# A change to a kernel

A Trainium2 kernel in raw Bass. Each change is traced through the code before it is run; then its result is given, and at the end why.

## The inputs

From the reference program:

~~~python
kernel_name = 'mk_macaron_d2_jaxref_r8_692c98'
~~~

The reference program's inputs, by name, type and shape:

~~~text
L0_attn_x: float32 [4, 1024, 128]
L0_attn_Wi: float32 [128, 128]
L0_attn_bi: float32 [128]
L0_attn_Wh: float32 [128, 128]
L0_attn_bh: float32 [128]
L0_ffn_w_up: float32 [512, 128]
L0_ffn_w_down: float32 [128, 512]
L1_attn_guidance_trajectories: float32 [64, 128]
L1_ffn_attn_mask: bool [512, 512]
L1_ffn_Wg: float32 [128, 16]
L1_ffn_Wq: float32 [16, 128, 64]
L1_ffn_bq: float32 [16, 64]
L1_ffn_Wkv: float32 [16, 128, 128]
L1_ffn_bkv: float32 [16, 128]
L1_ffn_Wo: float32 [16, 64, 128]
L1_ffn_bo: float32 [128]
L1_ffn_ln_g: float32 [128]
L1_ffn_ln_b: float32 [128]
~~~

## The kernel

This version passes the check below. Parts that the changes do not touch are left out, as marked.

~~~python
import math
from contextlib import ExitStack
import concourse.bass as bass
from concourse import mybir
fp32 = mybir.dt.float32
fp16 = mybir.dt.float16
bf16 = mybir.dt.bfloat16
ALU = mybir.AluOpType
ACT = mybir.ActivationFunctionType
P = 128
BATCH = 4
TIME = 1024
D = 128
FF = 512
BLOCKS = FF // P
STEPS = P // BATCH
TILES = TIME * BATCH // P
GUIDES = 64
WINDOW = 8
LN_EPS = 1e-5
RMS_EPS = 1e-8
MAG_EPS = 1e-6
WSUM_EPS = 1e-8
# ... lines 24 to 31 stand in the diff
    with ctx:
        def sb(name, shape, dt=fp32):
            return ctx.enter_context(nc.sbuf_tensor(name, shape, dt))
# ... lines 35 to 39 left out
        up_w = sb("up_w", [P, FF], fp16)
# ... lines 41 to 43 left out
        wi_parts = sb("wi_parts", [P, 3, P], bf16)
# ... lines 45 to 48 left out
        id32 = sb("id32", [P, P])
# ... lines 50 to 53 left out
        half_g = sb("half_g", [P, D])
        half_b = sb("half_b", [P, D])
        guide_hat = sb("guide_hat", [P, 2, P], fp16)
# ... lines 57 to 82 left out
        F = {}
        for s in ("pre", "post"):
            F[s] = dict(
                bn=sb(s + "_bn", [P, 6]), mv=sb(s + "_mv", [P, 3]), sd=sb(s + "_sd", [P, 2]),
                den=sb(s + "_den", [P, 1]), scale=sb(s + "_scale", [P, 1]), xs=sb(s + "_xs", [P, D]),
                a_hi=sb(s + "_a_hi", [P, P], fp16), a_lo=sb(s + "_a_lo", [P, P], fp16),
# ... lines 89 to 92 left out
        ln_bn, ln_mv, ln_r = sb("ln_bn", [P, 6]), sb("ln_mv", [P, 3]), sb("ln_r", [P, 1])
        xn = sb("xn", [P, D])
        xn_hi, xn_lo = sb("xn_hi", [P, P], fp16), sb("xn_lo", [P, P], fp16)
        x1 = [sb(f"x1_{i}", [P, D]) for i in range(2)]
        x2 = [sb(f"x2_{i}", [P, D]) for i in range(2)]
# ... lines 98 to 107 stand in the diff
        diff = sb("diff", [P, D])
        sq_junk = sb("sq_junk", [P, D])
        mag2, mag, magc, irec, imag = (sb(n, [P, 1]) for n in ("mag2", "mag", "magc", "irec", "imag"))
        mw, c1, c2, rsum = (sb(n, [P, 1]) for n in ("mw", "c1", "c2", "rsum"))
        unit = sb("unit", [P, D])
        u_hi, u_lo = sb("u_hi", [P, P], fp16), sb("u_lo", [P, P], fp16)
        th, omt, rec, ex = (sb(n, [P, P]) for n in ("th", "omt", "rec", "ex"))
        ex_hi, ex_lo = sb("ex_hi", [P, P], fp16), sb("ex_lo", [P, P], fp16)
        vn, v = sb("vn", [P, D]), sb("v", [P, D + 1])
# ... lines 117 to 121 left out
        U = [bank("U0"), bank("U1")]
        ZP = bank("ZP")
        DN = bank("DN")
        TA = bank("TA")
        down_bank = {"pre": DN, "post": U[0]}
        T, A, T_pre = TA[:, 0:P], TA[:, 2 * P:2 * P + D + 1], DN[:, 0:P]
        S = {}
        for s in ("pre", "post"):
            for n in ("bn", "mv", "ve", "sd", "den", "scale", "xs", "xsT", "a_hi", "a_lo", "up0", "up1", "g0", "g1",
# ... lines 131 to 141 stand in the diff
                  "pconst", "bsplit", "biased", "ones16", "lnready", "pads", "passed_sp"):
            S[n] = sem(n)
        z_ready, h_ready, hlo_ready = S["z"], S["h"], S["hlo"]
        near_ready, zp_ready, guess_ready = S["near"], S["zp"], S["guess"]
        block = ctx.enter_context(nc.Block())
        def after(eng, name, n):
            if isinstance(n, int) and n <= 0:
                return
            eng.wait_ge(S[name], n)
        def tile_of(t):
            return X[:, bass.ds(t * D, D)]
        def stages(r, only=None):
            if only:
                return tuple(only == s for s in ("pre", "first", "traj", "last"))
            if isinstance(r, int):
# ... lines 157 to 173 stand in the diff
        def _(sp):
            def moves(r, par, k, only=None):
# ... lines 176 to 198 stand in the diff
            sp.dma_start(rbias1[:, 1, :], b_h).then_inc(S["in_b1"], 16)
            sp.dma_start(dmask[:], diag_mask).then_inc(S["in_mask"], 16)
            for c in range(4):
                lo, hi = max(c * TILES // 4, 1), (c + 1) * TILES // 4
                sp.dma_start(X[:, lo * D:hi * D].rearrange("p (n d) -> p n d", d=D),
                             x[lo * P:hi * P, :].rearrange("(n p) d -> p n d", p=P)).then_inc(S["in_x" if c else "in_x1"], 16)
                if c == 0:
                    sp.dma_start(id16[:], ident16).then_inc(S["in_i16"], 16)
                    sp.dma_start(g32[:], guides).then_inc(S["in_g"], 16)
                    sp.dma_start(half_g[:], ln_g.partition_broadcast(P)).then_inc(S["in_ln"], 16)
                    sp.dma_start(half_b[:], ln_b.partition_broadcast(P)).then_inc(S["in_ln"], 16)
            sp.dma_start(rbias[:, 0, :], b_i[0].partition_broadcast(P)).then_inc(S["in_b"], 16)
            sp.dma_start(rbias[:, 1, :], b_h[0].partition_broadcast(P)).then_inc(S["in_b"], 16)
            sp.dma_start(weps[:], window_eps).then_inc(S["in_c"], 16)
            sp.dma_start(wmats[:], window_mats).then_inc(S["in_c"], 16)
# ... lines 214 to 222 left out
        def _(pool):
# ... lines 224 to 229 left out
            def bias_parts():
# ... lines 231 to 240 left out
                pool.wait_ge(S["in_id"], 16)
                pool.wait_ge(S["bsplit"], 5)
                for row in range(3):
                    nc.gpsimd.tensor_tensor(bpart[:, row, :], bpart[:, row, :],
                                            id32[:, row:row + 1].to_broadcast([P, P]),
                                            ALU.mult).then_inc(S["bsplit"], 1)
                pool.wait_ge(S["bsplit"], 7)
                nc.gpsimd.tensor_tensor(bias_rows[:], bpart[:, 0, :], bpart[:, 1, :], ALU.add).then_inc(S["bsplit"], 1)
                pool.wait_ge(S["bsplit"], 9)
                nc.gpsimd.tensor_tensor(bias_rows[:], bias_rows[:], bpart[:, 2, :], ALU.add).then_inc(S["biased"], 1)
            def g_low(s, n, half):
# ... lines 252 to 254 left out
                nc.gpsimd.tensor_tensor(
                    f["g_parts"][:, b, 1, :], f["g"][:, half * 256:half * 256 + 256].rearrange("p (b c) -> p b c", b=2),
                    f["g_parts"][:, b, 0, :], ALU.subtract).then_inc(S[s + f"glo{half}"], 1)
            def root(dst, src, exponent, need, made, n):
                after(pool, need, n)
                nc.gpsimd.tensor_tensor(dst, src, exponent, ALU.pow).then_inc(S[made], 1)
# ... lines 261 to 287 stand in the diff
                    root(mag[:], mag2[:], p_half[:, 0:1], "mag2", "mag", n_b)
                if k == 14 and first:
# ... lines 290 to 305 stand in the diff
                if k == 22 and r == 0:
                    bias_parts()
                if k == 25 and first:
                    root(F["post"]["rms"][:], F["post"]["ss"][:], p_half[:, 0:1], "postss", "postrms", n_a)
                if k == 29 and first:
# ... lines 311 to 313 left out
                    nc.gpsimd.tensor_tensor(N1["xb"][:], x3[:], half_b[:], ALU.add).then_inc(S["n1xb"], 1)
# ... lines 315 to 324 left out
        def _(act):
            def step(r, par, k):
# ... lines 327 to 329 left out
                else:
                    act.wait_ge(z_ready, r * STEPS + k)
                nc.scalar.activation(HF[:, cols], Z[par][:, cols], ACT.Tanh).then_inc(h_ready, 1)
                nc.scalar.activation(h_near[par][:, cols], Z[par][:, cols], ACT.Tanh).then_inc(near_ready, 1)
            def foresee(r, par, k):
                cols = slice(BATCH * k, BATCH * k + BATCH)
                act.wait_ge(zp_ready, r * STEPS + (k + 1))
                nc.scalar.activation(guess[par][:, cols], ZP[:, cols], ACT.Tanh).then_inc(guess_ready, 1)
            def high(dst, src, need, made, n, scale=1.0):
                after(act, need, n)
                nc.scalar.activation(dst, src, ACT.Copy, scale=scale).then_inc(S[made], 1)
            def gelu_high(s, n, half):
                after(act, s + f"up{half}", n)
                nc.scalar.activation(F[s]["g_parts"][:, 2 * half:2 * half + 2, 0, :],
                                     U[half][:, 0:256].rearrange("p (b c) -> p b c", b=2), ACT.Gelu)
            def gelu_full(s, n, half):
                nc.scalar.activation(F[s]["g"][:, half * 256:half * 256 + 256], U[half][:, 0:256],
                                     ACT.Gelu).then_inc(S[s + f"g{half}"], 1)
# ... lines 348 to 354 stand in the diff
                if k == 8 and first:
                    high(F["post"]["a_hi"][:], T, "postxsT", "posta_hi", n_a)
                if k == 9 and pre:
                    gelu_full("pre", n_pre, 0)
                if k == 10 and pre:
# ... lines 360 to 382 stand in the diff
                    high(xn_hi[:], T, "xnT", "xnhi", n_pre)
                if k == 27 and traj:
                    high(ex_hi[:], ex[:], "ex", "exhi", n_b)
# ... lines 386 to 393 left out
            act.wait_ge(S["ones"], 1)
# ... lines 395 to 401 left out
        def _(dve):
            def step(r, par, k):
                cols = slice(BATCH * k, BATCH * k + BATCH)
                dve.wait_ge(h_ready, r * STEPS + (k + 1))
                nc.vector.tensor_tensor(h_lo[par][:, cols], HF[:, cols], guess[par][:, cols],
                                        ALU.subtract).then_inc(hlo_ready, 1)
            def stats(dst, src, made):
                nc.vector.bn_stats(dst, src).then_inc(S[made], 1)
            def aggr(dst, src, need, made, n):
                after(dve, need, n)
                nc.vector.bn_aggr(dst, src).then_inc(S[made], 1)
            def add_eps(mv, need, made, n):
                after(dve, need, n)
                nc.vector.tensor_scalar(mv[:, 2:3], mv[:, 1:2], LN_EPS, None, ALU.add).then_inc(S[made], 1)
            def double_norm_eps(mv, need, made, n):
                after(dve, need, n)
                nc.vector.tensor_scalar(mv[:, 2:3], mv[:, 1:2], 1.0 + LN_EPS, LN_EPS * LN_EPS,
                                        ALU.mult, ALU.add).then_inc(S[made], 1)
# ... lines 420 to 425 stand in the diff
            def ffn_den(s, n):
                f = F[s]
                after(dve, s + "sd", n)
                nc.vector.scalar_tensor_tensor(f["den"][:], f["sd"][:, 1:2], RMS_EPS, f["sd"][:, 0:1],
                                               ALU.mult, ALU.add).then_inc(S[s + "den"], 1)
# ... lines 431 to 434 left out
            def sum_squares(s, n):
                f = F[s]
                after(dve, s + "gram", n)
                nc.vector.scalar_tensor_tensor(f["junk"][:], down_bank[s][:, P:3 * P], 1.0, dmask[:], ALU.mult, ALU.mult,
                                               accum_out=f["ss"][:]).then_inc(S[s + "ss"], 1)
            def out_den(s, n):
                f = F[s]
                after(dve, s + "rms", n)
                nc.vector.tensor_scalar(f["rden"][:], f["rms"][:], 2.0 / math.sqrt(FF), 2.0 * RMS_EPS,
                                        ALU.mult, ALU.add).then_inc(S[s + "rden"], 1)
# ... lines 445 to 448 left out
            def ffn_out(s, n, dst, res):
                f = F[s]
                after(dve, s + "rs", n)
                nc.vector.scalar_tensor_tensor(dst, down_bank[s][:, 0:P], f["rs"][:], res, ALU.mult,
                                               ALU.add).then_inc(S[s + "y"], 1)
            def fill(r, par, k, only=None):
                pre, first, traj, last = stages(r, only)
                n_pre, n_a, n_b, n_c = r + 2, r, r - 1, r - 2
                fp, fa = F["pre"], F["post"]
                pa, pb, pc = 1 - par, par, 1 - par
                prepared = r + 2 < TILES
                if r < 0:
                    if k == 0:
                        stats(fp["bn"][:], tile_of(0), "prebn")
                    if k == 1:
                        aggr(fp["mv"][:, 0:2], fp["bn"][:], "prebn", "premv", 1)
                        add_eps(fp["mv"], "premv", "preve", 1)
                    if k == 3:
                        ffn_den("pre", 1)
# ... lines 468 to 473 stand in the diff
                    stats(fp["bn"][:], tile_of(r + 2), "prebn")
                    aggr(fp["mv"][:, 0:2], fp["bn"][:], "prebn", "premv", r + 3)
                    add_eps(fp["mv"], "premv", "preve", r + 3)
                if k == 29 and r < 0:
                    ffn_den("pre", r + 3)
# ... lines 479 to 485 stand in the diff
                    after(dve, "x2", n_a)
                    stats(fa["bn"][:], x2[pa][:], "postbn")
                if k == 2:
# ... lines 489 to 496 stand in the diff
                    if last:
                        after(dve, "win", n_c)
                        e_col = 1 if r == 3 else 0
# ... lines 500 to 563 stand in the diff
                    if prepared and r >= 0:
                        normalise(fp["xs"][:], tile_of(r + 2), fp["mv"], fp["scale"][:], "prescale", "prexs", r + 3)
# ... lines 566 to 572 stand in the diff
                    after(dve, "mw", n_b)
                    nc.vector.tensor_scalar(c1[:], mw[:], igscale[:], (1.0 - GUIDE) * LO, ALU.mult,
# ... lines 575 to 599 stand in the diff
                    half = (k - 22) // 2
                    c = slice(half * P // 2, (half + 1) * P // 2)
                    after(dve, "vn" if half else "omt", n_b)
# ... lines 603 to 614 stand in the diff
                                                       ALU.mult).then_inc(S["ex"], 1)
                if k == 27:
                    if first:
# ... lines 618 to 628 left out
                if k == 29:
                    if traj:
                        after(dve, "infl", n_b)
                        nc.vector.reciprocal(rsum[:], A[:, D:D + 1]).then_inc(S["rsum"], 1)
                    if first:
                        after(dve, "posty", n_a)
                        stats(N1["bn"][:], x3[:], "n1bn")
                    if traj:
                        after(dve, "rsum", n_b)
# ... lines 638 to 652 stand in the diff
                                                       ALU.add).then_inc(S["vlo"], 1)
            def turn(r, par, k):
                if r == -1:
# ... lines 656 to 666 left out
            def ternary_weights(w, i):
                dve.wait_ge(S["thr_sum"], i + 1)
                for sign in (0, 1):
                    nc.vector.tensor_scalar(thr[:, 2 * sign + i:2 * sign + i + 1], (A, HF)[i][:, 0:1],
                                            (0.5 - sign) / (FF * D), None, ALU.mult).then_inc(S["thr"], 1)
                dve.wait_ge(S["thr"], 2 * i + 2)
                nc.vector.tensor_scalar(wtmp[:, i, :], w32[:, i, :], thr[:, 2 + i:3 + i], None,
                                        ALU.is_lt).then_inc(S["below"], 1)
                dve.wait_ge(S["below"], i + 1)
                nc.vector.scalar_tensor_tensor(w[:], w32[:, i, :], thr[:, i:i + 1], wtmp[:, i, :], ALU.is_gt,
                                               ALU.subtract).then_inc(S["tern"], 1)
            def recurrent_weights():
                dve.wait_ge(S["in_b1"], 32)
                nc.vector.tensor_tensor(bias[:], rbias1[0:1, 0, :], rbias1[0:1, 1, :], ALU.add).then_inc(S["tern"], 1)
                dve.wait_ge(S["in_r"], 32)
                nc.vector.tensor_scalar(wh_low[:], rw32[:, 1, :], HALF_MAX, -HALF_MAX, ALU.min,
                                        ALU.max).then_inc(S["tern"], 1)
                for i, w in enumerate((wi_parts, wh_parts)):
                    nc.vector.tensor_copy(w[:, 0, :], rw32[:, i, :]).then_inc(S["split"], 1)
                for i, w in enumerate((wi_parts, wh_parts)):
                    dve.wait_ge(S["split"], 1 + i)
                    nc.vector.tensor_tensor(rtmp[:, i, :], rw32[:, i, :], w[:, 0, :],
                                            ALU.subtract).then_inc(S["split"], 1)
# ... lines 690 to 692 left out
                for i, w in enumerate((wi_parts, wh_parts)):
                    dve.wait_ge(S["split"], 5 + i)
                    nc.vector.tensor_tensor(w[:, 2, :], rtmp[:, i, :], w[:, 1, :], ALU.subtract).then_inc(S["tern"], 1)
            def first_tile(k):
                if k == 0:
                    dve.wait_ge(S["in_x0"], 16)
# ... lines 699 to 707 stand in the diff
                    recurrent_weights()
                if k == 16:
                    dve.wait_ge(S["in_mask"], 16)
            def prepare_guides(k):
# ... lines 712 to 714 left out
                if k == 10:
                    dve.wait_ge(S["in_g"], 16)
                    dve.wait_ge(S["pads"], 2)
                    nc.vector.tensor_tensor(gwork[:], g32[:], g32[:], ALU.mult).then_inc(S["gprep"], 1)
# ... lines 719 to 723 left out
                if k == 13:
                    dve.wait_ge(S["in_ln"], 32)
                    nc.vector.tensor_scalar(half_g[:], half_g[:], 0.5, None, ALU.mult).then_inc(S["lnready"], 1)
                    nc.vector.tensor_scalar(half_b[:], half_b[:], 0.5, None, ALU.mult).then_inc(S["lnready"], 1)
# ... lines 728 to 769 left out
        def _(pe):
            def mm(dst, stationary, moving, start, stop):
                return nc.tensor.matmul(dst, stationary, moving, start=start, stop=stop, skip_group_check=True)
# ... lines 773 to 787 left out
            def ahead_step(r, par, k):
                cols = slice(BATCH * k, BATCH * k + BATCH)
                side, last = before(par, k)
# ... lines 791 to 795 left out
            def low_step(r, par, k):
                cols = slice(BATCH * k, BATCH * k + BATCH)
                side, last = before(par, k)
# ... lines 799 to 803 left out
            def up(s, n, i):
                b, part = i // 2, i % 2
                if s == "post" and i == 4:
                    after(pe, "preg1", min(n + 2, TILES))
                if i == 0:
                    after(pe, s + "a_lo", n)
                a = F[s]["a_lo" if part else "a_hi"]
                last = mm(U[b // 2][:, (b % 2) * P:(b % 2) * P + P], up_w[:, b * P:b * P + P], a[:], part == 0,
                          part == 1)
                if i in (3, 7):
                    last.then_inc(S[s + f"up{i // 4}"], 1)
            def down(s, n, i):
                b, part = i // 2, i % 2
                if i in (0, 4):
                    after(pe, s + f"glo{i // 4}", n)
                mm(down_bank[s][:, 0:P], F[s]["g_parts"][:, b, part, :], down_w[:, b * D:b * D + D], i == 0, i == 7)
            def gram(s, b):
                g = F[s]["g_parts"]
                last = mm(down_bank[s][:, P:3 * P], g[:, b, 0, :], g[:, b, :, :].rearrange("p a c -> p (a c)"),
# ... lines 823 to 829 stand in the diff
                mm(Z[1 - par][:, 0:P], bias_rows[:], ones16[:], True, False)
# ... lines 831 to 840 stand in the diff
            def fill(r, par, k, only=None):
                pre, first, traj, last = stages(r, only)
                pa, pb, pc = 1 - par, par, 1 - par
                if k == 0 and first:
# ... lines 845 to 847 left out
                    mm(DN[:, 0:P], h_lo[pa][:], id16[:], False, True).then_inc(S["hT"], 1)
                if k == 1 and last:
                    after(pe, "vlo", r - 2)
                    whole = r == 3
                    mm(A, wmats[:, 4 if whole else 0, :], v_hi[pc][:], True, False)
                    done = mm(A, wmats[:, 5 if whole else 1, :], v_lo[pc][:], False, whole)
                    if not whole:
# ... lines 855 to 861 stand in the diff
                if k == 4 and pre and r > 0:
                    if r == 1:
# ... lines 864 to 877 stand in the diff
                    for i in range(4):
                        up("post", r, i)
                if k == 11 and pre:
# ... lines 881 to 885 left out
                if k == 13 and pre:
                    for i in range(4, 8):
                        down("pre", r + 2, i)
# ... lines 889 to 918 stand in the diff
                if k == 27 and pre:
                    input_product(r + 2, par, 4)
                if k == 28 and traj:
                    after(pe, "exlo", r - 1)
# ... lines 923 to 935 stand in the diff
                    pe.wait_ge(S["gprep"], 3)
                    nc.tensor.transpose(A[0:1, 0:GUIDES], gsm[:, 1:2], id32[0:GUIDES, 0:GUIDES]).then_inc(S["gpe"], 1)
                if r == 0 and k == 16:
                    pe.wait_ge(S["gprep"], 5)
                    mm(A[:, 64:65], ones32[0:1, :], gone[0:1, 1:2], True, True).then_inc(S["gpe"], 1)
                if r == 0 and k == 27:
                    pe.wait_ge(S["gprep"], 11)
                    pe.wait_ge(S["xnlo"], 2)
                    nc.tensor.transpose(A[:, 0:GUIDES], gwork[:], id32[0:GUIDES, 0:GUIDES]).then_inc(S["gpe"], 1)
            def turn(r, par, k):
# ... lines 946 to 952 left out
                    pe.wait_ge(S["in_c"], 32)
                if not opening and not (r == -1):
                    ahead_step(r, par, k)
# ... lines 956 to 962 stand in the diff
            for r, stage, k in after_recurrence():
                fill(r, r % 2, k, stage)
def window_constants():
# ... lines 966 to 968 left out
    for to in range(STEPS):
# ... lines 970 to 977 left out
        unit = 10 * max(w - 1, 1)
# ... lines 979 to 1019 left out
~~~

## The check

Each version is built for the chip and then run in the instruction-level simulator with its race detector on. The run must end, and the outputs must be finite and agree with the reference within bounds. A version can fail by a data race, a semaphore race, a deadlock, NaN or inf, wrong values, a read of memory that it has not written, or a refusal by the build. The simulator fills memory that was never written with NaN and refuses most reads of bytes that still belong to an earlier tile.

## Change 1, to the kernel above

~~~diff
--- before.py
+++ after.py
@@ -24,8 +24,6 @@
 GUIDE = 0.4
 HALF_MAX = 65504.0
 LO = 2048.0
-SHIFT_SLOT = 8
-TAIL_DELAY = 6
 def build(nc, x, wup_t, wdown_t, wi_t, wh_t, b_i, b_h, guides, ln_g, ln_b, ident32, ident16, diag_mask,
           window_mats, window_eps, out):
     ctx = ExitStack()
@@ -98,10 +96,10 @@
         x3 = sb("x3", [P, D])
         x4 = [sb(f"x4_{i}", [P, D]) for i in range(2)]
         x5 = sb("x5", [P, D])
-        N1 = dict(bn=sb("n1_bn", [P, 6]), mv=sb("n1_mv", [P, 3]), r=sb("n1_r", [P, 1]), u=sb("n1_u", [P, D]),
-                  ug=sb("n1_ug", [P, D]), xb=sb("n1_xb", [P, D]))
-        N2 = dict(bn=sb("n2_bn", [P, 6]), mv=sb("n2_mv", [P, 3]), r=sb("n2_r", [P, 1]), u=sb("n2_u", [P, D]),
-                  ug=sb("n2_ug", [P, D]), xb=sb("n2_xb", [P, D]))
+        N1 = dict(bn=sb("n1_bn", [P, 6]), mv=sb("n1_mv", [P, 3]), r=sb("n1_r", [P, 1]), t=sb("n1_t", [P, D]),
+                  xb=sb("n1_xb", [P, D]))
+        N2 = dict(bn=sb("n2_bn", [P, 6]), mv=sb("n2_mv", [P, 3]), r=sb("n2_r", [P, 1]), t=sb("n2_t", [P, D]),
+                  xb=sb("n2_xb", [P, D]))
         e_bn, e_mv, e_r = sb("e_bn", [P, 6]), sb("e_mv", [P, 3]), sb("e_r", [P, 1])
         emb = [sb(f"emb{i}", [P, D]) for i in range(2)]
         emb_before = sb("emb_before", [P, D])
@@ -131,11 +129,11 @@
                       "glo0", "glo1", "gram", "ss", "rms", "rden", "rs", "y"):
                 S[s + n] = sem(s + "_" + n)
         for n in ("lnbn", "lnmv", "lnve", "lnr", "xn", "xnT", "xnhi", "xnlo", "hT", "x2",
-                  "n1bn", "n1mv", "n1ve", "n1r", "n1u", "n1ug", "n1xb", "x4", "ebn", "emv", "eve", "er", "emb",
+                  "n1bn", "n1mv", "n1ve", "n1r", "n1t", "n1xb", "x4", "ebn", "emv", "eve", "er", "emb",
                   "shift", "diff", "mag2", "mag", "magc", "irec", "imag", "mw", "c1", "unit", "unitT",
                   "uhi", "ulo", "dots", "th", "omt", "rec0", "rec1", "ex", "exhi", "exlo", "infl", "rsum", "c2",
                   "vn", "v", "vhi", "vlo", "win", "wden", "wrec", "wscale", "x5", "n2bn", "n2mv", "n2ve", "n2r",
-                  "n2u", "n2ug", "n2xb", "x6",
+                  "n2t", "n2xb", "x6",
                   "z", "h", "near", "zp", "guess", "hlo", "xi", "xi16", "stored",
                   "in_x0", "in_x1", "in_x", "in_up", "in_down", "in_id", "in_mask", "in_r", "in_b1", "in_b", "in_g", "in_i16", "in_c", "in_ln",
                   "split", "abs", "thr_sum", "thr", "tern", "below", "gprep", "gps", "gpe", "ones",
@@ -157,17 +155,20 @@
                 return (r + 1 < TILES, 0 <= r - 1 < TILES, 0 <= r - 2 < TILES, 0 <= r - 3 < TILES)
             return True, True, True, True
         def after_recurrence():
+            def behind_first(k):
+                return k + (0 if k <= 10 else 6 if k <= 17 else 7 if k <= 19 else 8 if k <= 23 else 11 if k == 24 else 12)
             placed = [(k, TILES, "first", k) for k in range(STEPS)]
             for k in range(STEPS):
-                late = TAIL_DELAY if k > SHIFT_SLOT else 0
                 placed.append((k, TILES, "last", k))
-                placed.append((k + late, TILES, "traj", k))
-                placed.append((STEPS - 1 + TAIL_DELAY + k, TILES + 1, "last", k))
-                placed.append((STEPS - 1 + late + k, TILES + 1, "traj", k))
-                placed.append((2 * STEPS - 1 + TAIL_DELAY + k, TILES + 2, "last", k))
+                placed.append((behind_first(k), TILES, "traj", k))
+                placed.append((43 + k, TILES + 1, "last", k))
+                placed.append((k + (31 if k <= 10 else 29), TILES + 1, "traj", k))
+                placed.append((60 + k, TILES + 2, "last", k))
             rank = {(TILES, "first"): 0, (TILES, "last"): 1, (TILES, "traj"): 2, (TILES + 1, "last"): 3,
                     (TILES + 1, "traj"): 4, (TILES + 2, "last"): 5}
             return [(r, stage, k) for _, r, stage, k in sorted(placed, key=lambda e: (e[0], rank[e[1], e[2]]))]
+        def unit_bank(r):
+            return DN[:, 0:P] if r == TILES + 1 else T
         def pre_count(r):
             return min(r + 2, TILES) if isinstance(r, int) else r + 2
         @block.sync
@@ -176,23 +177,23 @@
                 _, _, traj, last = stages(r, only)
                 n_b, n_c = r - 1, r - 2
                 row, col = (r - 3) * P, (r - 3) * D
-                if k == 7 and traj:
+                if k == 6 and traj:
                     after(sp, "emb", n_b)
                     sp.dma_start(emb_before[BATCH:P, :], emb[par][0:P - BATCH, :]).then_inc(S["shift"], 16)
                     if r == 2:
                         sp.dma_start(emb_before[0:BATCH, :], emb[par][0:BATCH, :]).then_inc(S["shift"], 16)
-                if k == 13 and traj and r - 1 < TILES:
+                if k == 12 and traj and r - 1 < TILES:
                     after(sp, "diff", n_b)
                     sp.dma_start(emb_before[0:BATCH, :], emb[par][P - BATCH:P, :]).then_inc(S["shift"], 16)
-                if k == 14 and last:
+                if k == 10 and last:
                     after(sp, "x6", n_c)
                     sp.sem_inc(S["passed_sp"], 1)
                     sp.dma_start(out[bass.ds(row, P), :], X[:, bass.ds(col, D)]).then_inc(S["stored"], 16)
             sp.dma_start(X[:, 0:D], x[0:P, :]).then_inc(S["in_x0"], 16)
             sp.dma_start(w32[:, 0, :], wup_t).then_inc(S["in_up"], 16)
+            sp.dma_start(id32[:], ident32).then_inc(S["in_id"], 16)
             sp.dma_start(w32[:, 1, :].rearrange("p (b d) -> p b d", b=BLOCKS),
                          wdown_t.rearrange("(b p) d -> p b d", p=P)).then_inc(S["in_down"], 16)
-            sp.dma_start(id32[:], ident32).then_inc(S["in_id"], 16)
             sp.dma_start(rw32[:, 0, :], wi_t).then_inc(S["in_r"], 16)
             sp.dma_start(rw32[:, 1, :], wh_t).then_inc(S["in_r"], 16)
             sp.dma_start(rbias1[:, 0, :], b_i).then_inc(S["in_b1"], 16)
@@ -261,27 +262,21 @@
             def fill(r, par, k, only=None):
                 pre, first, traj, last = stages(r, only)
                 n_pre, n_a, n_b, n_c = r + 2, r, r - 1, r - 2
-                if k == (23 if r < 0 else 12) and r + 2 < TILES:
+                if k == (23 if r < 0 else 10) and r + 2 < TILES:
                     root(F["pre"]["sd"][:], F["pre"]["mv"][:, 1:3], p_half[:], "preve", "presd", r + 3)
-                if k == 0 and traj:
-                    after(pool, "n1u", n_b)
-                    nc.gpsimd.tensor_tensor(N1["ug"][:], N1["u"][:], half_g[:], ALU.mult).then_inc(S["n1ug"], 1)
                 if k == 1 and r < 0:
                     root(F["pre"]["sd"][:], F["pre"]["mv"][:, 1:3], p_half[:], "preve", "presd", n_pre)
                 if k == 3 and first:
                     root(F["post"]["sd"][:], F["post"]["mv"][:, 1:3], p_half[:], "postve", "postsd", n_a)
-                if k == 5 and traj:
+                if k == 4 and traj:
                     root(e_r[:], e_mv[:, 2:3], p_mhalf[:], "eve", "er", n_b)
-                if k == 6 and last:
+                if k == 5 and last:
                     after(pool, "x5", n_c)
                     nc.gpsimd.tensor_tensor(N2["xb"][:], x5[:], half_b[:], ALU.add).then_inc(S["n2xb"], 1)
-                if k == 8 and last:
+                if k == 7 and last:
                     root(N2["r"][:], N2["mv"][:, 2:3], p_mhalf[:], "n2ve", "n2r", n_c)
                 if k == 9 and pre:
                     g_low("pre", n_pre, 0)
-                if k == 10 and last:
-                    after(pool, "n2u", n_c)
-                    nc.gpsimd.tensor_tensor(N2["ug"][:], N2["u"][:], half_g[:], ALU.mult).then_inc(S["n2ug"], 1)
                 if k == 11 and pre:
                     g_low("pre", n_pre, 1)
                 if k == 13 and traj:
@@ -290,16 +285,15 @@
                     g_low("post", n_a, 0)
                 if k == 16 and r == 0:
                     root(gsm[:, 2:3], gsm[:, 0:1], p_half[0:GUIDES, 0:1], "gprep", "gps", 2)
+                if k == 16 and traj:
+                    after(pool, "unit", n_b)
+                    nc.gpsimd.tensor_tensor(vn[:], unit[:], c1[:].to_broadcast([P, D]), ALU.mult).then_inc(S["vn"], 1)
                 if k == 17:
-                    if traj:
-                        after(pool, "unit", n_b)
-                        nc.gpsimd.tensor_tensor(vn[:], unit[:], c1[:].to_broadcast([P, D]),
-                                                ALU.mult).then_inc(S["vn"], 1)
                     if pre:
                         root(F["pre"]["rms"][:], F["pre"]["ss"][:], p_half[:, 0:1], "press", "prerms", n_pre)
                 if k == 18 and r == 0:
                     root(gscale[:], gmax2[:], p_half[:, 0:1], "gprep", "gps", 6)
-                if k == 19 and first:
+                if k == 18 and first:
                     g_low("post", n_a, 1)
                 if k == 22 and pre:
                     root(ln_r[:], ln_mv[:, 2:3], p_mhalf[:], "lnve", "lnr", n_pre)
@@ -348,7 +342,7 @@
             def fill(r, par, k, only=None):
                 pre, first, traj, last = stages(r, only)
                 n_pre, n_a, n_b, n_c = r + 2, r, r - 1, r - 2
-                if k == 4 and pre:
+                if k == 3 and pre:
                     high(F["pre"]["a_hi"][:], T_pre, "prexsT", "prea_hi", n_pre)
                 if k == 7 and pre:
                     gelu_high("pre", n_pre, 0)
@@ -360,23 +354,23 @@
                     gelu_high("pre", n_pre, 1)
                 if k == 11 and pre:
                     gelu_full("pre", n_pre, 1)
-                if k == 12 and first:
-                    gelu_high("post", n_a, 0)
-                if k == 13 and traj:
+                if k == 12 and traj:
                     after(act, "diff", n_b)
                     nc.scalar.activation(sq_junk[:], diff[:], ACT.Square, accum_out=mag2[:]).then_inc(S["mag2"], 1)
+                if k == 13 and first:
+                    gelu_high("post", n_a, 0)
                 if k == 14 and first:
                     gelu_full("post", n_a, 0)
                 if k == 15 and traj:
                     after(act, "mag", n_b)
                     nc.scalar.activation(mw[:], mag[:], ACT.Tanh, scale=2.0).then_inc(S["mw"], 1)
-                if k == 17 and first:
+                if k == 16 and first:
                     gelu_high("post", n_a, 1)
-                if k == 18 and traj:
-                    high(u_hi[:], T, "unitT", "uhi", n_b)
-                if k == 19 and first:
+                if k == 17 and traj:
+                    high(u_hi[:], unit_bank(r), "unitT", "uhi", n_b)
+                if k == 18 and first:
                     gelu_full("post", n_a, 1)
-                if k == 21 and traj:
+                if k == 20 and traj:
                     after(act, "dots", n_b)
                     nc.scalar.activation(th[:], A[:, 0:P], ACT.Tanh).then_inc(S["th"], 1)
                 if k == 25 and pre:
@@ -420,6 +414,10 @@
             def normalise(dst, src, mv, scale, need, made, n):
                 after(dve, need, n)
                 nc.vector.tensor_scalar(dst, src, mv[:, 0:1], scale, ALU.subtract, ALU.mult).then_inc(S[made], 1)
+            def gained(dst, src, mv, need, made, n):
+                after(dve, need, n)
+                nc.vector.scalar_tensor_tensor(dst, src, mv[:, 0:1], half_g[:], ALU.subtract,
+                                               ALU.mult).then_inc(S[made], 1)
             def low(dst, src, hi, need, made, n):
                 after(dve, need, n)
                 nc.vector.tensor_tensor(dst, src, hi, ALU.subtract).then_inc(S[made], 1)
@@ -468,6 +466,8 @@
                         ffn_scale("pre", 1)
                     if k == 4:
                         normalise(fp["xs"][:], tile_of(0), fp["mv"], fp["scale"][:], "prescale", "prexs", 1)
+                    if k == 6:
+                        low(fp["a_lo"][:], T_pre, fp["a_hi"][:], "prea_hi", "prea_lo", 1)
                     if k == 18:
                         dve.wait_ge(S["in_x1"], 16)
                 if k == 18 and r < 0:
@@ -479,7 +479,9 @@
                     ffn_scale("pre", r + 3)
                     normalise(fp["xs"][:], tile_of(r + 2), fp["mv"], fp["scale"][:], "prescale", "prexs", r + 3)
                 if k == 0 and traj:
-                    normalise(N1["u"][:], x3[:], N1["mv"], N1["r"][:], "n1r", "n1u", n_b)
+                    after(dve, "n1r", n_b)
+                    nc.vector.scalar_tensor_tensor(x4[pb][:], N1["t"][:], N1["r"][:], N1["xb"][:], ALU.mult,
+                                                   ALU.add).then_inc(S["x4"], 1)
                 if k == 1 and first:
                     after(dve, "hT", n_a)
                     nc.vector.tensor_tensor(x2[pa][:], DN[:, 0:P], x1[pa][:], ALU.add).then_inc(S["x2"], 1)
@@ -489,8 +491,8 @@
                     if first:
                         aggr(fa["mv"][:, 0:2], fa["bn"][:], "postbn", "postmv", n_a)
                     if traj:
-                        after(dve, "n1ug", n_b)
-                        nc.vector.tensor_tensor(x4[pb][:], N1["ug"][:], N1["xb"][:], ALU.add).then_inc(S["x4"], 1)
+                        after(dve, "x4", n_b)
+                        stats(e_bn[:], x4[pb][:], "ebn")
                     if first:
                         add_eps(fa["mv"], "postmv", "postve", n_a)
                 if k == 3:
@@ -500,64 +502,63 @@
                         nc.vector.tensor_tensor(wden[:], A[:, D:D + 1], weps[:, e_col:e_col + 1],
                                                 ALU.max).then_inc(S["wden"], 1)
                     if traj:
-                        after(dve, "x4", n_b)
-                        stats(e_bn[:], x4[pb][:], "ebn")
+                        aggr(e_mv[:, 0:2], e_bn[:], "ebn", "emv", n_b)
                     if last:
                         after(dve, "wden", n_c)
                         nc.vector.reciprocal(wrec[:], wden[:]).then_inc(S["wrec"], 1)
+                    if traj:
+                        add_eps(e_mv, "emv", "eve", n_b)
+                    if last:
                         after(dve, "wrec", n_c)
                         nc.vector.tensor_tensor(wscale[:], wrec[:], gscale[:], ALU.mult).then_inc(S["wscale"], 1)
                 if k == 4:
-                    if traj:
-                        aggr(e_mv[:, 0:2], e_bn[:], "ebn", "emv", n_b)
+                    if pre and r >= 0:
+                        low(fp["a_lo"][:], T_pre, fp["a_hi"][:], "prea_hi", "prea_lo", n_pre)
                     if last:
                         after(dve, "wscale", n_c)
                         nc.vector.scalar_tensor_tensor(x5[:], A[:, 0:D], wscale[:], x4[pc][:], ALU.mult,
                                                        ALU.add).then_inc(S["x5"], 1)
-                    if traj:
-                        add_eps(e_mv, "emv", "eve", n_b)
                 if k == 5:
                     if first:
                         ffn_den("post", n_a)
-                    if pre:
-                        low(fp["a_lo"][:], T_pre, fp["a_hi"][:], "prea_hi", "prea_lo", n_pre)
+                    if traj:
+                        normalise(emb[pb][:], x4[pb][:], e_mv, e_r[:], "er", "emb", n_b)
                     if first:
                         ffn_scale("post", n_a)
                 if k == 6:
                     if first:
                         normalise(fa["xs"][:], x2[pa][:], fa["mv"], fa["scale"][:], "postscale", "postxs", n_a)
-                    if traj:
-                        normalise(emb[pb][:], x4[pb][:], e_mv, e_r[:], "er", "emb", n_b)
-                if k == 7 and last:
-                    after(dve, "x5", n_c)
-                    stats(N2["bn"][:], x5[:], "n2bn")
-                if k == 8:
+                    if last:
+                        after(dve, "x5", n_c)
+                        stats(N2["bn"][:], x5[:], "n2bn")
+                if k == 7:
                     if last:
                         aggr(N2["mv"][:, 0:2], N2["bn"][:], "n2bn", "n2mv", n_c)
                     if prepared and r >= 0:
                         stats(fp["bn"][:], tile_of(r + 2), "prebn")
                     if last:
                         double_norm_eps(N2["mv"], "n2mv", "n2ve", n_c)
-                if k == 9:
-                    if first:
-                        low(fa["a_lo"][:], T, fa["a_hi"][:], "posta_hi", "posta_lo", n_a)
+                if k == 8:
+                    if last:
+                        gained(N2["t"][:], x5[:], N2["mv"], "n2mv", "n2t", n_c)
                     if prepared and r >= 0:
                         aggr(fp["mv"][:, 0:2], fp["bn"][:], "prebn", "premv", r + 3)
-                if k == 10:
+                if k == 9:
+                    if first:
+                        low(fa["a_lo"][:], T, fa["a_hi"][:], "posta_hi", "posta_lo", n_a)
                     if last:
-                        normalise(N2["u"][:], x5[:], N2["mv"], N2["r"][:], "n2r", "n2u", n_c)
-                    if prepared and r >= 0:
-                        add_eps(fp["mv"], "premv", "preve", r + 3)
-                if k == 12 and traj:
+                        after(dve, "n2r", n_c)
+                        nc.vector.scalar_tensor_tensor(tile_of(r - 3), N2["t"][:], N2["r"][:], N2["xb"][:], ALU.mult,
+                                                       ALU.add).then_inc(S["x6"], 1)
+                if k == 10 and prepared and r >= 0:
+                    add_eps(fp["mv"], "premv", "preve", r + 3)
+                if k == 11 and traj:
                     after(dve, "shift", 32 * n_b)
                     nc.vector.tensor_tensor(diff[:], emb[pb][:], emb_before[:], ALU.subtract).then_inc(S["diff"], 1)
-                if k == 13 and last:
-                    after(dve, "n2ug", n_c)
-                    nc.vector.tensor_tensor(tile_of(r - 3), N2["ug"][:], N2["xb"][:], ALU.add).then_inc(S["x6"], 1)
-                if k == 14 and prepared and r >= 0:
+                if k == 13 and prepared and r >= 0:
                     ffn_den("pre", r + 3)
                     ffn_scale("pre", r + 3)
-                if k == 15:
+                if k == 14:
                     if traj:
                         after(dve, "mag", n_b)
                         nc.vector.tensor_scalar(magc[:], mag[:], MAG_EPS, None, ALU.max).then_inc(S["magc"], 1)
@@ -566,7 +567,7 @@
                     if traj:
                         after(dve, "magc", n_b)
                         nc.vector.reciprocal(irec[:], magc[:]).then_inc(S["irec"], 1)
-                if k == 16 and traj:
+                if k == 15 and traj:
                     after(dve, "irec", n_b)
                     nc.vector.scalar_tensor_tensor(imag[:], mag[:], MAG_EPS, irec[:], ALU.is_gt,
                                                    ALU.mult).then_inc(S["imag"], 1)
@@ -575,25 +576,25 @@
                                             ALU.mult).then_inc(S["c1"], 1)
                     after(dve, "imag", n_b)
                     nc.vector.tensor_scalar(unit[:], diff[:], imag[:], None, ALU.mult).then_inc(S["unit"], 1)
+                if k == 16 and traj:
+                    nc.vector.tensor_scalar(v[:, D:D + 1], mw[:], LO, None, ALU.mult)
                 if k == 17 and pre:
                     sum_squares("pre", n_pre)
                 if k == 18 and traj:
-                    nc.vector.tensor_scalar(v[:, D:D + 1], mw[:], LO, None, ALU.mult)
-                    low(u_lo[:], T, u_hi[:], "uhi", "ulo", n_b)
+                    low(u_lo[:], unit_bank(r), u_hi[:], "uhi", "ulo", n_b)
                 if k == 19 and pre:
                     out_den("pre", n_pre)
                     out_scale("pre", n_pre)
-                if k == 20 and pre:
-                    ffn_out("pre", n_pre, x1[1 - par][:], tile_of(r + 1))
-                if k == 21:
+                if k == 20:
                     if pre:
-                        after(dve, "prey", n_pre)
-                        stats(ln_bn[:], x1[1 - par][:], "lnbn")
+                        ffn_out("pre", n_pre, x1[1 - par][:], tile_of(r + 1))
                     if traj:
                         after(dve, "th", n_b)
                         nc.vector.tensor_scalar(omt[:], th[:], -1.0, 1.0, ALU.mult, ALU.add).then_inc(S["omt"], 1)
-                    if pre:
-                        aggr(ln_mv[:, 0:2], ln_bn[:], "lnbn", "lnmv", n_pre)
+                if k == 21 and pre:
+                    after(dve, "prey", n_pre)
+                    stats(ln_bn[:], x1[1 - par][:], "lnbn")
+                    aggr(ln_mv[:, 0:2], ln_bn[:], "lnbn", "lnmv", n_pre)
                 if k == 22 and pre:
                     add_eps(ln_mv, "lnmv", "lnve", n_pre)
                 if k in (22, 24) and traj:
@@ -603,12 +604,11 @@
                     nc.vector.reciprocal(rec[:, c], omt[:, c]).then_inc(S[f"rec{half}"], 1)
                 if k == 23 and pre:
                     normalise(xn[:], x1[1 - par][:], ln_mv, ln_r[:], "lnr", "xn", n_pre)
-                if k == 25:
-                    if first:
-                        sum_squares("post", n_a)
+                if k == 25 and first:
+                    sum_squares("post", n_a)
+                if k == 26:
                     if pre:
                         low(xn_lo[:], T, xn_hi[:], "xnhi", "xnlo", n_pre)
-                if k == 26:
                     if traj:
                         after(dve, "rec1", n_b)
                         nc.vector.scalar_tensor_tensor(ex[:], th[:], 1.0, rec[:], ALU.add,
@@ -638,15 +638,19 @@
                         nc.vector.tensor_scalar(c2[:], rsum[:], mw[:], GUIDE * LO, ALU.mult,
                                                 ALU.mult).then_inc(S["c2"], 1)
                 if k == 30:
+                    if first:
+                        aggr(N1["mv"][:, 0:2], N1["bn"][:], "n1bn", "n1mv", n_a)
                     if traj:
                         after(dve, "c2", n_b)
                         nc.vector.scalar_tensor_tensor(v[:, 0:D], A[:, 0:D], c2[:], vn[:], ALU.mult,
                                                        ALU.add).then_inc(S["v"], 1)
                     if first:
-                        aggr(N1["mv"][:, 0:2], N1["bn"][:], "n1bn", "n1mv", n_a)
+                        double_norm_eps(N1["mv"], "n1mv", "n1ve", n_a)
                 if k == 31:
                     if first:
-                        double_norm_eps(N1["mv"], "n1mv", "n1ve", n_a)
+                        if r == 1:
+                            dve.wait_ge(S["lnready"], 2)
+                        gained(N1["t"][:], x3[:], N1["mv"], "n1mv", "n1t", n_a)
                     if traj:
                         after(dve, "vhi", n_b)
                         nc.vector.scalar_tensor_tensor(v_lo[pb][:], v_hi[pb][:], -LO, v[:], ALU.mult,
@@ -699,9 +703,9 @@
                 if k == 3:
                     sum_weights("in_up", 0)
                 if k == 5:
+                    ternary_weights(up_w, 0)
+                if k == 7:
                     sum_weights("in_down", 1)
-                if k == 7:
-                    ternary_weights(up_w, 0)
                 if k == 8:
                     ternary_weights(down_w, 1)
                 if k == 9:
@@ -823,7 +827,7 @@
                           b == 0, b == BLOCKS - 1)
                 if b == BLOCKS - 1:
                     last.then_inc(S[s + "gram"], 1)
-            def transpose(src, need, n, made, dst=T):
+            def transpose(src, need, n, made, dst):
                 after(pe, need, n)
                 nc.tensor.transpose(dst, src, id32[:]).then_inc(S[made], 1)
             def biases(par):
@@ -831,10 +835,10 @@
             def first_biases(i):
                 mm(Z[i][:, 0:P], bias[:], ones32[0:1, :], True, False)
             def input_product(n, par, i):
-                if i == 0:
-                    after(pe, "xnlo", n)
-                w, a = [(wi_parts[:, 0, :], xn_hi[:]), (wi_parts[:, 0, :], xn_lo[:]), (wi_parts[:, 1, :], xn_hi[:]),
-                        (wi_parts[:, 1, :], xn_lo[:]), (wi_parts[:, 2, :], xn_hi[:])][i]
+                if i in (0, 3):
+                    after(pe, "xnlo" if i else "xnhi", n)
+                w, a = [(wi_parts[:, 2, :], xn_hi[:]), (wi_parts[:, 1, :], xn_hi[:]), (wi_parts[:, 0, :], xn_hi[:]),
+                        (wi_parts[:, 1, :], xn_lo[:]), (wi_parts[:, 0, :], xn_lo[:])][i]
                 last = mm(Z[1 - par][:, 0:P], w, a, False, False)
                 if i == 4:
                     last.then_inc(S["xi"], 1)
@@ -855,7 +859,9 @@
                         mm(A, wmats[:, 2, :], v_hi[1 - pc][:], False, False)
                         done = mm(A, wmats[:, 3, :], v_lo[1 - pc][:], False, True)
                     done.then_inc(S["win"], 1)
-                if k == 3 and pre:
+                if k == 2 and pre:
+                    if r == -1:
+                        pe.wait_ge(S["in_id"], 16)
                     if r == 1:
                         pe.wait_ge(S["gprep"], 17)
                     transpose(F["pre"]["xs"][:], "x2" if first else "prexs", r if first else r + 2, "prexsT", T_pre)
@@ -864,14 +870,13 @@
                         pe.wait_ge(S["ones16"], 1)
                         pe.wait_ge(S["biased"], 1)
                     biases(par)
-                if k == 6 and pre:
+                if k in (5, 6) and pre:
+                    if r == -1 and k == 5:
+                        pe.wait_ge(S["tern"], 1)
                     for i in range(4):
-                        up("pre", r + 2, i)
+                        up("pre", r + 2, 4 * (k - 5) + i)
                 if k == 7 and first:
-                    transpose(F["post"]["xs"][:], "postxs", r, "postxsT")
-                if k == 8 and pre:
-                    for i in range(4, 8):
-                        up("pre", r + 2, i)
+                    transpose(F["post"]["xs"][:], "postxs", r, "postxsT", T)
                 if k == 10 and first:
                     if r == TILES:
                         after(pe, "preg0", r)
@@ -889,30 +894,31 @@
                 if k in (14, 15) and pre:
                     gram("pre", 2 * k - 28)
                     gram("pre", 2 * k - 27)
-                if k == 17 and traj:
-                    transpose(unit[:], "unit", r - 1, "unitT")
-                if k == 18 and first:
+                if k == 16 and traj:
+                    transpose(unit[:], "unit", r - 1, "unitT", unit_bank(r))
+                if k == 17 and first:
                     for i in range(4):
                         down("post", r, i)
-                if k == 19 and traj:
+                if k == 18 and traj:
+                    after(pe, "uhi", r - 1)
+                    mm(A[:, 0:P], guide_hat[:, 0, :], u_hi[:], True, False)
+                    mm(A[:, 0:P], guide_hat[:, 1, :], u_hi[:], False, False)
                     after(pe, "ulo", r - 1)
-                    mm(A[:, 0:P], guide_hat[:, 0, :], u_hi[:], True, False)
-                    mm(A[:, 0:P], guide_hat[:, 0, :], u_lo[:], False, False)
-                    mm(A[:, 0:P], guide_hat[:, 1, :], u_hi[:], False, True).then_inc(S["dots"], 1)
+                    mm(A[:, 0:P], guide_hat[:, 0, :], u_lo[:], False, True).then_inc(S["dots"], 1)
+                if k == 20 and first:
+                    for i in range(4, 8):
+                        down("post", r, i)
+                if k in (21, 22) and first:
+                    gram("post", 2 * k - 42)
+                    gram("post", 2 * k - 41)
                 if r == -1 and k == 19:
                     pe.wait_ge(S["tern"], 6)
                     first_biases(0)
                     first_biases(1)
-                if k in (22, 23) and first:
-                    gram("post", 2 * k - 44)
-                    gram("post", 2 * k - 43)
-                if k == 21 and first:
-                    for i in range(4, 8):
-                        down("post", r, i)
                 if k == 24 and pre:
                     if r == 0:
                         pe.wait_ge(S["gprep"], 6)
-                    transpose(xn[:], "xn", r + 2, "xnT")
+                    transpose(xn[:], "xn", r + 2, "xnT", T)
                 if k == 26 and pre:
                     for i in range(4):
                         input_product(r + 2, par, i)
@@ -923,13 +929,10 @@
                     mm(A, ex_hi[:], guide_val[:, 0, :], True, False)
                     mm(A, ex_hi[:], guide_val[:, 1, :], False, False)
                     mm(A, ex_lo[:], guide_val[:, 0, :], False, True).then_inc(S["infl"], 1)
-                if r == -1 and k in (4, 5):
-                    i = k - 4
-                    pe.wait_ge(S["ones"], 1)
+                if r == -1 and k in (1, 7):
+                    i = k // 7
                     pe.wait_ge(S["abs"], i + 1)
                     mm((A, HF)[i][:, 0:1], ones32[:], absum[:, i:i + 1], True, True).then_inc(S["thr_sum"], 1)
-                if r == -1 and k == 5:
-                    pe.wait_ge(S["tern"], 1)
                 if r == -1 and k == 9:
                     pe.wait_ge(S["tern"], 2)
                 if r == 0 and k == 13:
@@ -956,7 +959,6 @@
                     low_step(r, par, k)
                 if k:
                     fill(r, par, k - 1)
-            pe.wait_ge(S["in_id"], 16)
             for r in range(-1, TILES):
                 for k in range(STEPS):
                     turn(r, r % 2, k)
~~~

### Trace

**Step 1. Hunks in order.**
- Constants: `SHIFT_SLOT` and `TAIL_DELAY` go.
- Buffers: `u`, `ug` of N1 and N2 become one `t`. Semaphores `n1t`, `n2t` replace four names.
- `after_recurrence`: new tail offsets. `unit_bank(r)` gives `DN[:, 0:P]` at r = TILES+1 and `T` otherwise.
- SP: shift, wrap and store slots become 6, 12, 10. The `id32` load precedes `in_down`.
- Pool: the `ug` products go; slots move earlier.
- ACT: slots move; `u_hi` reads `unit_bank(r)`.
- DVE: `gained` is new; x4 and x6 become `t*r + xb`; most slots move; `a_lo` and `xn_lo` move.
- First tile: ternary and sum slots swap.
- PE: `input_product` is reordered and waits `xnhi`, then `xnlo`; the pre `up` goes to k = 5, 6; the dots go to k = 18 with split waits; the start-up `ones` wait and the outer `in_id` wait go.

**Step 2. Does start-up deadlock?** PE at r = -1, k = 1 waits `abs` 1, from `sum_weights` at DVE k = 3. DVE k = 5 waits `thr_sum` 1, raised by that matmul. PE k = 2 waits `in_id` and `prexs`; DVE k = 4 makes `xs`, and ACT k = 3 copies it. DVE k = 6 makes `a_lo`. PE k = 5 waits `tern` 1 and `prea_lo` 1. PE k = 7 waits `abs` 2, from DVE k = 7; DVE k = 8 then waits `thr_sum` 2. There is no cycle. The first use of `id32` is the k = 2 transpose, now behind `pe.wait_ge(S["in_id"], 16)`. Whether `ones32` is ordered before the k = 1 matmul depends on the left-out body of `sum_weights`; this stays open.

**Step 3. Is the new normalisation the same arithmetic?** Formerly ((x - mean) * r) * g + xb; now ((x - mean) * g) * r + xb. It agrees up to rounding. `half_g` is written by DVE at r = 0, k = 13, and `dve.wait_ge(S["lnready"], 2)` at r = 1 precedes its first read. The operands are SBUF tensors and [P, 1] scalars, which are legal.

**Step 4. Is `t` ordered before its reader?** `gained` raises `n1t` at k = 31; x4 waits only `n1r`, whose chain comes from `n1ve` at k = 30, before `t` was written. No printed line waits `n1t` or `n2t`. The Trainium skill says a same-engine Vector read after write is unsafe without a wait, although one intervening Vector instruction removed the stale read when measured. In the main loop, the step's `h_lo` instruction may intervene and its `h_ready` wait may carry the order; the body of `turn` is partly left out. In the tail, no recurrence step stands in between. For N2 at r = TILES+2, k = 8 then k = 9, `after(dve, "n2r", n_c)` is the only printed wait. This is a possible race, not yet the strongest one.

**Step 5. The `xb` operand.** Pool writes `N2["xb"]` at k = 5 and `n2r` at k = 7, so `n2r` follows it in Pool order on the same partitions, which the same Q7 core serves. N1's root is in left-out lines.

**Step 6. Pre and post FFN banks.** The pre `up` 0..3 at k = 5 writes U[0], last read by `ffn_out` post. PE waits `prea_lo`, which DVE raises after that read in its strict FIFO. The pre `up` 4..7 writes U[1], last read by ACT at k = 18; `prea_hi`, raised by a later ACT instruction, precedes `prea_lo`. The post grams at 21 and 22 start after `down` ends at 20, so their start flag clears no open group. These close.

**Step 7. `input_product` split.** Products 0..2 need only `xn_hi`, and `after(pe, "xnlo" if i else "xnhi", n)` gives it. They write Z while DVE reads T for `xn_lo`; Z and TA are separate names used as separate accumulators, and the wait at i = 3 covers both `xn_lo` uses. The sum has the same five terms.

**Step 8. The dots, main loop.** T and A are slices of one bank: `T, A, ... = TA[:, 0:P], TA[:, 2 * P:2 * P + D + 1]`. PE now runs `after(pe, "uhi", r - 1)` and writes `mm(A[:, 0:P], guide_hat[:, 0, :], u_hi[:], True, False)`. DVE at k = 18 runs `low(u_lo[:], unit_bank(r), u_hi[:], "uhi", "ulo", n_b)`, reading T. Both sides wait on the same `uhi` and on nothing of each other. The removed order was the `ulo` wait before the first matmul; it now stands before the third only. At r = 2, n = 1, as soon as `uhi` is 1, PE may write TA columns 256..383 while DVE reads TA columns 0..127, in all four quadrants. The PSUM page says TensorE writing and VectorE reading one bank × quadrant collide even at disjoint columns. For r = 2..TILES nothing printed closes this.

**Step 9. Does `unit_bank` save the tail?** At r = TILES+1 the transpose goes to DN, so the T read is gone. The positions are: last k = 1 at 44 writes the window into A; DVE last k = 3 at 46 and k = 4 at 47 read it for `wden` and `x5`. Traj k = 16, 17, 18 stand at 45, 46, 47. DVE order at 47 is `x5` (rank 3), then `u_lo` (rank 4), so `ulo` used to imply that `x5` had read A. `uhi` does not: ACT gets it from `unitT`, which follows `unit` at DVE position 44. After `uhi`, PE overwrites `A[:, 0:P]` while `nc.vector.scalar_tensor_tensor(x5[:], A[:, 0:D], ...)` may still be pending. That is the same bytes, with no order.

**Step 10. Other moved slots.** `emb` feeds SP at 6; `shift` feeds `diff` at DVE 11; `diff` feeds ACT 12 and the SP wrap at 12. The `omt` and `th` waits remain, and the `xn` transpose at 24 follows `omt` through DVE order, so `th` has read A. The store at 10 waits `x6` from DVE 9. These close.

**Step 11. Weighing.** Start-up, arithmetic and the FFN banks hold. The early release of the dots by `uhi` leaves a TA conflict in every main-loop trip from r = 2, and a same-byte race on A in the tail. The missing `n1t`/`n2t` waits would give the same class. The forecast is a data race, met first at the first trajectory tile's dots.

Verdict before the run: it fails with a data race (chance of passing: 12 in 100).

### Result

The version failed with a data race.

~~~text
RaceCondition: Single-core race (core 0)
READ(n1_t) without proper synchronization with prior op WRITE(n1_t) which is DVE instruction #177, but this READ is only synchronized with DVE instructions through #176.
Prior Instruction I-7783 : DVE TensorScalarPtr wait:S[n1mv]>=1 out=[dt.float32@n1_t_set:[[128, 128], [1, 128]]] in=[dt.float32@x3_set:[[128, 128], [1, 128]], dt.float32@n1_mv_set:[[3, 128], [1, 1]], dt.float32@half_g_set:[[128, 128], [1, 128]]] op0=AluOpType.subtract reverse0=False op1=AluOpType.mult reverse1=False apply_transpose=False is_tensor_scalar_addr=False is_scalar_tensor_tensor=True is_tensor_tensor_scan=False negate_second_output=False  update:S[n1t]++1
Current Instruction I-7787 : DVE TensorScalarPtr wait:S[n1r]>=1 out=[dt.float32@x4_0_set:[[128, 128], [1, 128]]] in=[dt.float32@n1_t_set:[[128, 128], [1, 128]], dt.float32@n1_r_set:[[1, 128], [1, 1]], dt.float32@n1_xb_set:[[128, 128], [1, 128]]] op0=AluOpType.mult reverse0=False op1=AluOpType.add reverse1=False apply_transpose=False is_tensor_scalar_addr=False is_scalar_tensor_tensor=True is_tensor_tensor_scan=False negate_second_output=False  update:S[x4]++1
~~~

## Trying a fix

Step 4 found it: x4 (I-7787) waits `n1r` only, while I-7783 (DVE #177) writes `n1_t` and raises `n1t`; the reader is synchronized through #176. Both normalisations need their `t` wait. The patch also closes steps 8 and 9: `ulo` must precede the first dot.

~~~diff
--- before.py
+++ after.py
@@ -480,4 +480,5 @@
                     normalise(fp["xs"][:], tile_of(r + 2), fp["mv"], fp["scale"][:], "prescale", "prexs", r + 3)
                 if k == 0 and traj:
+                    after(dve, "n1t", n_b)
                     after(dve, "n1r", n_b)
                     nc.vector.scalar_tensor_tensor(x4[pb][:], N1["t"][:], N1["r"][:], N1["xb"][:], ALU.mult,
@@ -548,4 +549,5 @@
                         low(fa["a_lo"][:], T, fa["a_hi"][:], "posta_hi", "posta_lo", n_a)
                     if last:
+                        after(dve, "n2t", n_c)
                         after(dve, "n2r", n_c)
                         nc.vector.scalar_tensor_tensor(tile_of(r - 3), N2["t"][:], N2["r"][:], N2["xb"][:], ALU.mult,
@@ -901,8 +903,7 @@
                         down("post", r, i)
                 if k == 18 and traj:
-                    after(pe, "uhi", r - 1)
+                    after(pe, "ulo", r - 1)
                     mm(A[:, 0:P], guide_hat[:, 0, :], u_hi[:], True, False)
                     mm(A[:, 0:P], guide_hat[:, 1, :], u_hi[:], False, False)
-                    after(pe, "ulo", r - 1)
                     mm(A[:, 0:P], guide_hat[:, 0, :], u_lo[:], False, True).then_inc(S["dots"], 1)
                 if k == 20 and first:
~~~

Each `gained` raises its count once per tile: `n1t` reaches r - 1 before trip r, and `n2t` reaches r - 2 in the slot before its reader, so neither wait can block for good. `ulo` follows `uhi`, and in the tail also `x5`, so it frees both TA and A; it moves ahead of two matmuls that signal nobody. The remaining risk is a race in the last stages, which the stopped run never reached. Chance of passing: 82 in 100.

The patched version passed the check.

The run confirms that the patched version passes the check; it was not run on a chip. The `n1t` wait cures the reported fault, and neither new wait is excess order. The `n2t` wait and the `ulo` hunk were tested only together with it. Given up is the early start of two dots on `uhi`. For N1, calling `gained` before `double_norm_eps` would likely also serve; its root line is left out.

## Why change 1 failed

The deciding rule, from the Trainium skill's page on VectorE and confirmed by the message, is that DVE order does not make a read after write safe without a semaphore. Before the change the product went from DVE to Pool and back, so `n1u` and `n1ug` carried the order.

A chip may be exposed: in the tail, `gained` and the x4 read both stand at position 31 with no Vector instruction between, only the wait on `n1r`, which may or may not last long enough. In the main loop an intervening one may hide it, as measured on that page. Not run on a chip.

The trace in hindsight. The reported pair was found in step 4, but only as possible; another pair was ranked first.

Step 11 is false: "met first at the first trajectory tile's dots". The first report is `n1_t` at k == 0 of r = 2, ahead of the dots at k == 18.

The result settles step 4's doubt for the checker: `h_ready` "may carry the order" fails, since order stops at #176. The N2 pair was not reported; the patched version adds its wait too.

Steps 8 and 9, the early dots, were not reached by the failing run, so no run shows whether the check would report them. The patched version does not have them: it waits `ulo` before the first matmul.

Step 2's `ones32` order, step 3's r = 0 for `half_g` and step 6's last U[0] read rested on left-out lines.

To carry over. When a detour through another engine is replaced by two instructions on the Vector engine, check that the reader waits on the writer's semaphore or on one whose counted increment is ordered after the write, because a wait on a sibling operand's chain that forks before the write does not cover it.
